# A change to a kernel

A Trainium2 kernel in Tile. Each change is traced through the code before it is run; then its result is given, and at the end why.

## The inputs

From the reference program:

~~~python
kernel_name = 'mk_conv_attn_hybrid_d4_conv_nchw96_8ba86c'
~~~

The reference program's inputs, by name, type and shape:

~~~text
x: float32 [4, 96, 64, 64]
L0_conv_ln_g: float32 [2, 96]
L0_conv_ln_b: float32 [2, 96]
L0_conv_in_w: float32 [2, 96, 384]
L0_conv_conv_w: float32 [2, 192, 4]
L0_conv_conv_b: float32 [2, 192]
L0_conv_xproj_w: float32 [2, 192, 38]
L0_conv_dt_w: float32 [2, 6, 192]
L0_conv_dt_b: float32 [2, 192]
L0_conv_A_log: float32 [2, 192, 16]
L0_conv_Dp: float32 [2, 192]
L0_conv_out_w: float32 [2, 192, 96]
L0_conv_gp_w: float32 [96, 96]
L0_conv_gp_b: float32 [96]
L0_conv_fus_w: float32 [96, 192]
L0_conv_fus_b: float32 [96]
L0_conv_bn_g: float32 [96]
L0_conv_bn_b: float32 [96]
L1_conv_conv_w: float32 [96, 1, 7, 7]
L1_conv_conv_b: float32 [96]
L1_conv_ln_g: float32 [96]
L1_conv_ln_b: float32 [96]
L1_conv_w1: float32 [96, 384]
L1_conv_b1: float32 [384]
L1_conv_w2: float32 [384, 96]
L1_conv_b2: float32 [96]
L1_conv_layer_scale: float32 [96, 1, 1]
L2_attn_Wqkv: float32 [96, 288]
L2_attn_bqkv: float32 [288]
L2_attn_Wff: float32 [96, 96]
L2_attn_bff: float32 [96]
L2_ffn_W1: float32 [384, 96]
L2_ffn_b1: float32 [384]
L2_ffn_W2: float32 [96, 384]
L2_ffn_b2: float32 [96]
L3_attn_w1: float32 [192, 96]
L3_attn_bn1_gamma: float32 [192]
L3_attn_bn1_beta: float32 [192]
L3_attn_bn1_mean: float32 [192]
L3_attn_bn1_var: float32 [192]
L3_attn_r: float32 [192, 192]
L3_attn_i: float32 [192, 192]
L3_attn_rb: float32 [192]
L3_attn_ib: float32 [192]
L3_attn_w2: float32 [96, 192]
L3_attn_bn2_gamma: float32 [96]
L3_attn_bn2_beta: float32 [96]
L3_attn_bn2_mean: float32 [96]
L3_attn_bn2_var: float32 [96]
L3_ffn_W1: float32 [384, 96]
L3_ffn_b1: float32 [384]
L3_ffn_W2: float32 [96, 384]
L3_ffn_b2: float32 [96]
~~~

## The kernel

This version passes the check below. Parts that the changes do not touch are left out, as marked.

~~~python
from contextlib import ExitStack
import numpy as np
import concourse.bass as bass
import concourse.tile as tile
from concourse import mybir
from concourse.masks import make_identity
F32 = mybir.dt.float32
F16 = mybir.dt.float16
F8 = mybir.dt.float8e5
BF16 = mybir.dt.bfloat16
AF = mybir.ActivationFunctionType
ALU = mybir.AluOpType
PSUM = bass.MemoryType.PSUM
DRAM = bass.MemoryType.DRAM
B, C, HW, L = 4, 96, 64, 4096
NT = B * L
T = 1024
NSC = L // T
MB = 512
EPS = 1e-5
DIN, NST, DTR = 192, 16, 6
HID = 384
N1, N2, NF = 128, 32, 192
ACT_EXP_LN = "natural_log_exp_and_others"
# ... lines 25 to 41 left out
class Net:
    def __init__(self, tc, ins, out):
        self.tc, self.nc, self.ins, self.out = tc, tc.nc, ins, out
    def v(self, name, j=0, w=1):
        a = V96[name][0] + j
        return self.vec[:, a : a + w]
    def v128(self, name, j=0, w=1):
        a = V128[name][0] + j
        return self.vec128[:, a : a + w]
    def rsqrt(self, pool, src, name):
        nc = self.nc
        p, n = src.shape
        r = pool.tile([p, n], F32, name=name, tag=name)
        nc.scalar.activation(r, src, AF.Sqrt, bias=self.eps[:p])
        nc.vector.reciprocal(r, r)
        return r
    def consts(self, ctx):
        tc, nc, ins = self.tc, self.nc, self.ins
        pool = ctx.enter_context(tc.tile_pool(name="const", bufs=1))
        self.cpool = pool
        self.vec = pool.tile([C, NV96], F32, name="vec")
        nc.sync.dma_start(self.vec, ins["vec96"])
        self.vec128 = pool.tile([128, NV128], F32, name="vec128")
        nc.sync.dma_start(self.vec128, ins["vec128"])
        self.ones = pool.tile([C, C], F32, name="ones")
        nc.vector.memset(self.ones, 1.0)
        self.eps = pool.tile([128, 1], F32, name="eps")
        nc.vector.memset(self.eps, EPS)
        self.ident = pool.tile([128, 128], F32, name="ident")
        make_identity(nc, self.ident)
        self.center = pool.tile([C, C], F32, name="center")
        nc.vector.tensor_scalar_add(self.center, self.ident[:C, :C], -1.0 / C)
        self.stats = pool.tile([C, NT // MB, 6], F32, name="stats")
        self.osc = pool.tile([C, 1], F32, name="osc")
        self.osh = pool.tile([C, 1], F32, name="osh")
    def layer0(self, dram, scratch):
        tc, nc, ins = self.tc, self.nc, self.ins
        x_in = ins["x"]
        with ExitStack() as ctx:
            cp = ctx.enter_context(tc.tile_pool(name="l0c", bufs=1))
            psum = ctx.enter_context(tc.tile_pool(name="l0p", bufs=2, space=PSUM))
            psum_x = ctx.enter_context(tc.tile_pool(name="l0x", bufs=2, space=PSUM))
            psum_y = ctx.enter_context(tc.tile_pool(name="l0y", bufs=2, space=PSUM))
            exp_ln = lambda: tc.keep_in_program_order(nc.scalar.preload_act_table_set(ACT_EXP_LN))
            exp_ln()
            def load(pool, name, shape, dtype=F32):
                t = pool.tile(shape, dtype, name=name)
                nc.sync.dma_start(t, ins[name])
                return t
            def small(rows, cols):
                return psum.tile([128, MB], F32, name="w_ps", tag="ps")[:rows, :cols]
            w_x = cp.tile([C + 1, 2, 4, DIN], F32, name="w_x")
            w_z = cp.tile([C + 1, 2, DIN], F32, name="w_z")
            sel_b = cp.tile([C, 4, 128], BF16, name="sel_bq")
            part = cp.tile([C, 2, C], BF16, name="partq")
            fo = cp.tile([128, 3, C], F32, name="fo")
            dp = cp.tile([128, 2, 3, 128], F32, name="dp")
            sel_r = load(cp, "sel_r", [128, 32])
            xproj = load(cp, "xproj", [128, 3, 2, 3 * 2 * NST + DTR])
            dtw = cp.tile([97 + DTR, 2, DIN], F32, name="dtw")
# ... lines 102 to 106 left out
            nega = cp.tile([128, 48], F32, name="nega")
            fbias = cp.tile([C, B], F32, name="fbias")
            pooled = cp.tile([C, B * NSC], F32, name="pooled")
            with tc.tile_pool(name="l0s", bufs=1) as wk:
# ... lines 111 to 114 left out
                one = wk.tile([1, C + 1], F32, name="one")
                nc.vector.memset(one, 1.0)
                rows = wk.tile([C + 1, 2 * 4 * DIN], F32, name="conv_taps")
# ... lines 118 to 122 left out
                bias = wk.tile([C + 1, 2, DIN], F32, name="conv_bias")
                nc.sync.dma_start(bias[C:], ins["conv_bias"])
                aug = wk.tile([C, C + 1], F32, name="aug")
                for i in range(2):
# ... lines 127 to 132 left out
                    nc.vector.tensor_add(w_x[C:, i, 3], w_x[C:, i, 3], bias[C:, i])
                    nc.vector.tensor_copy(w_z[:, i], ps[:, DIN:])
                    for p in range(3):
                        nc.vector.tensor_scalar_mul(dp[:, i, p], self.ident, self.v128("Dp", 3 * i + p))
# ... lines 137 to 143 left out
            wk = ctx.enter_context(tc.tile_pool(name="l0w", bufs=1))
            halo = cp.tile([C + 1, B, 2, 3], F32, name="halo")
            state = cp.tile([128, B, 2, 24], F32, name="state")
            n = cp.tile([C + 1, T + 3], F32, name="n")
            nc.vector.memset(n[C:], 1.0)
            dbl = cp.tile([97 + DTR, T], F32, name="dbl")
            nc.vector.memset(dbl[C:], 1.0)
            r3s = [cp.tile([C, T], BF16, name=f"r3{k}") for k in range(2)]
            for r3 in r3s:
                nc.vector.memset(r3, 0.0)
            xd = dram.tile([C, B, T], F32, name="xd")
            halves = [slice(a, a + MB) for a in range(0, T, MB)]
            AHEAD = 3
            def tile_ps(rows=C):
                return psum.tile([128, MB], F32, name="ps", tag="ps")[:rows]
            def mm(ps, w, rhs, start=True, stop=True, shift=0, **kw):
                for at in halves:
                    at_in = slice(at.start + shift, at.stop + shift)
                    nc.tensor.matmul(ps[:, at], w, rhs[:, at_in], start=start, stop=stop, **kw)
            both = [(at, slice(64 * q, 64 * q + 64)) for q, at in enumerate(halves)]
            def spread(ws, rhs, p):
                ps = tile_ps(128)
                for k, (w, shift) in enumerate(ws):
                    for at, rows in both:
                        nc.tensor.matmul(
                            ps[rows],
                            w[:, 64 * p : 64 * p + 64],
                            rhs[:, at.start + shift : at.stop + shift],
                            start=k == 0,
                            stop=k == len(ws) - 1,
                            skip_group_check=True,
                        )
                return ps
            def join(pss, w, x, start=True):
                for p in range(3):
                    for ps, (at, rows) in zip(pss, both):
                        nc.tensor.matmul(ps, w[rows, p], x[rows, p], start=start and p == 0, stop=p == 2)
            def exp_set():
                nc.scalar.preload_act_table_set(ACT_EXP_LN)
            def global_pool():
                for b in range(B):
                    for s in range(NSC):
                        xt = wk.tile([128, T + 1], F32, name="gp_x", tag="hs", bufs=9)[:C, :T]
                        nc.sync.dma_start(xt, x_in[b, :, s * T : (s + 1) * T])
                        k = b * NSC + s
                        nc.vector.reduce_sum(pooled[:, k : k + 1], xt, axis=mybir.AxisListType.X)
                    yield
                pool4 = cp.tile([C, B], F32, name="pool4")
                nc.vector.reduce_sum(pool4, pooled.rearrange("p (b s) -> p b s", b=B), axis=mybir.AxisListType.X)
                ps = small(C, B)
                nc.tensor.matmul(ps, gpw, pool4, start=True, stop=True)
                gp = cp.tile([C, B], F32, name="gp")
                nc.scalar.activation(gp, ps, AF.Relu, scale=1.0 / L, bias=self.v("gp_b"))
                yield
                ps = small(C, B)
                nc.tensor.matmul(ps, fus[:, 1, :], gp, start=True, stop=True)
                nc.scalar.activation(fbias, ps, AF.Identity, bias=self.v("fus_b"))
                yield
            def load_x(b, s, i):
                x = wk.tile([C, T], F32, name="x", tag="x", bufs=2)
                nc.sync.dma_start(x, xd[:, b] if i else x_in[b, :, s * T : (s + 1) * T])
                return x
            def first_stage(k):
                b, s, i = items[k]
                m = made[k]
                steps = {}
                def at_slot(t):
                    def keep(f):
                        steps.setdefault(t - 24, []).append(f)
                    return keep
                @at_slot(-10)
                def _():
                    m["xn"] = load_x(b, s, i)
                    if s == 0:
                        nc.gpsimd.memset(n[:, :3], 0.0)
                    else:
                        nc.gpsimd.tensor_copy(n[:, :3], halo[:, b, i])
                @at_slot(-6)
                def _():
                    m["ps"] = [tile_ps(), tile_ps()]
                    for at, ps in zip(halves, m["ps"]):
                        nc.tensor.matmul(ps, self.center, m["xn"][:, at], start=True, stop=True)
                @at_slot(-5)
                def _():
                    m["sq"] = wk.tile([C, T], F32, name="sq", tag="sq")
                    for at, ps in zip(halves, m["ps"]):
                        nc.scalar.activation(m["sq"][:, at], ps, AF.Square)
                        nc.scalar.copy(n[:C, 3 + at.start : 3 + at.stop], ps)
                @at_slot(-4)
                def _():
                    m["ps"] = [tile_ps(), tile_ps()]
                    for at, ps in zip(halves, m["ps"]):
                        nc.tensor.matmul(ps, self.ones, m["sq"][:, at], start=True, stop=True)
                @at_slot(-3)
                def _():
                    for ps in m["ps"]:
                        nc.scalar.activation(ps, ps, AF.Ln, scale=1.0 / C, bias=self.eps[:C])
                        nc.scalar.activation(ps, ps, AF.Exp, scale=-0.5)
                @at_slot(-2)
                def _():
                    for at, ps in zip(halves, m["ps"]):
                        x = n[:C, 3 + at.start : 3 + at.stop]
                        nc.vector.tensor_mul(x, x, ps)
                    if s < NSC - 1:
                        nc.gpsimd.tensor_copy(halo[:, b, i], n[:, T:])
                def parts_of(name, ws, rhs, slots, bufs):
                    def into(p, ps):
                        if p == 0:
                            m[name] = wk.tile([128, 3, MB], F32, name=name, tag=name, bufs=bufs)
                        nc.scalar.copy(m[name][:, p], ps)
                    for p, (t, out) in enumerate(slots):
                        at_slot(t)(lambda p=p: m.update({(name, p): spread(ws, rhs, p)}))
                        at_slot(out)(lambda p=p: into(p, m[name, p]))
                parts_of("xc", [(w_x[:, i, k], k) for k in range(4)], n, ((-1, 0), (0, 1), (2, 3)), 2)
                @at_slot(3)
                def _():
                    nc.scalar.activation(m["xc"], m["xc"], AF.Silu)
                    exp_set()
                nb = 6 * NST + DTR
                r3 = m["r3"] = r3s[k % 2]
                @at_slot(5)
                def _():
                    m["ps"] = [tile_ps(128), tile_ps(128)]
                    join([ps[:nb] for ps in m["ps"]], xproj[:, :, i], m["xc"])
                @at_slot(6)
                def _():
                    for at, ps in zip(halves, m["ps"]):
                        nc.scalar.copy(r3[:32, at], ps[:32])
                        nc.scalar.copy(dbl[:nb, at], ps[:nb])
                    cd = m["cd"] = dram.tile([2 * NST, T], F32, name="cd", tag="cd", bufs=2)
                    nc.sync.dma_start(cd, dbl[: 2 * NST])
                def less(r):
                    for at, ps in zip(halves, m["ps"]):
                        nc.tensor.matmul(ps[:C], part[:, r], r3[:, at], start=False, stop=True, skip_group_check=True)
                def next_part(r):
                    rows = slice(32 * r + 32, 32 * r + 64)
                    for at, ps in zip(halves, m["ps"]):
                        nc.scalar.copy(r3[rows, at], ps[rows])
                for r in range(2):
                    at_slot(7 + 2 * r)(lambda r=r: less(r))
                    at_slot(8 + 2 * r)(lambda r=r: next_part(r))
                parts_of("delta", [(dtw[:, i], 0)], dbl, ((10, 11), (10, 11), (11, 12)), 1)
                @at_slot(12)
                def _():
                    nc.scalar.activation(m["delta"], m["delta"], AF.Softplus)
                    exp_set()
                parts_of("z", [(w_z[:, i], 3)], n, ((16, 17), (16, 17), (17, 18)), 2)
                @at_slot(13)
                def _():
                    m["dd"] = dram.tile([DIN, T], F32, name="dd", tag="dd", bufs=2)
                    for at, rows in both:
                        nc.sync.dma_start(m["dd"].rearrange("(p c) t -> c p t", p=3)[:, :, at], m["delta"][rows])
                def du(p, n):
                    if p == 0:
                        m["ud"] = dram.tile([DIN, T], F32, name="ud", tag="ud", bufs=2)
                    of = slice(p, p + n)
                    u = wk.tile([128, 2, MB], F32, name="du", tag="du")[:, :n]
                    nc.gpsimd.tensor_mul(u, m["delta"][:, of], m["xc"][:, of])
                    to = m["ud"].rearrange("(p c) t -> c p t", p=3)[:, of]
                    for at, rows in both:
                        nc.sync.dma_start(to[:, :, at], u[rows])
                at_slot(14)(lambda: du(0, 1))
                at_slot(20)(lambda: du(1, 2))
                @at_slot(19)
                def _():
                    nc.scalar.activation(m["z"], m["z"], AF.Silu)
                    exp_set()
                for p in range(3):
                    for j in range(2):
                        at_slot((16, 24, 32)[p] + j)(lambda p=p, j=j: load_d(m, "dd", p, j))
                        at_slot((18, 26, 34)[p] + j)(lambda p=p, j=j: load_d(m, "ud", p, j))
                for g, t in ((0, 10), (1, 21), (3, 23), (2, 25)):
                    at_slot(t)(lambda g=g: load_c(m, g))
                at_slot(12)(lambda: load_b(m, 3))
                at_slot(15)(lambda: load_b(m, 2))
                return steps
            def load_s(made, name, row, bufs):
                t = wk.tile([128, T], F32, name=name, tag=name, bufs=bufs)
                for s4 in range(4):
                    nc.sync.dma_start(
                        t[32 * s4 : 32 * s4 + 32], made["cd"][row + s4 : row + s4 + 1].to_broadcast([32, T])
                    )
                return t
            def load_c(made, g):
                made["crep", g] = load_s(made, "crep", NST + 4 * g, 5)
            def load_b(made, g):
                made["brep", g] = load_s(made, f"brep{g}", 4 * g, g - 1)
            def load_d(made, k, p, j):
                t = wk.tile([128, T], F32, name=f"{k}b", tag=f"{k}b", bufs=4)
                row = 64 * p + 32 * j
                for s4 in range(4):
                    nc.sync.dma_start(t[32 * s4 : 32 * s4 + 32], made[k][row : row + 32])
                made[k, p, j] = t
            items = [(b, s, i) for s in range(NSC) for i in range(2) for b in range(B)]
            made = [{} for _ in items]
            eight = [(0, 0), (0, 1), (3, 0), (1, 1), (1, 0), (3, 1), (2, 0), (2, 1)]
            order = [(p, g, j) for p in range(3) for g, j in eight]
            pool_tiles = (2, 5, 7, 10, 13, 15, 18, 21)
            group_starts = (0, 3, 6, 8, 11, 14, 16, 19, 22)
            NTL = len(order)
            last = len(items) * NTL
            def on_pool(m):
                return m % NTL in pool_tiles
            def column(t):
                h, g, j = order[t]
                return (h * 2 + j) * 4 + g
            def rep(m):
                k, t = divmod(m, NTL)
                x = psum_x.tile([128, T], F32, name="rep", tag="xu")
                mm(x, sel_b[:, order[t][1], :], made[k]["r3"])
                u = psum_x.tile([128, T], F32, name="u", tag="xu")
                return x, u
            def exp(m):
                k, t = divmod(m, NTL)
                h, g, j = order[t]
                col = items[k][2] * 24 + column(t)
                if on_pool(m):
                    da = psum_x.tile([128, T], F32, name="dap", tag="xu")
                else:
                    da = wk.tile([128, T], F32, name="da", tag="da", bufs=AHEAD + 1)
                made[k]["da", t] = da
                nc.scalar.activation(da, made[k]["dd", h, j], AF.Exp, scale=nega[:, col : col + 1])
            def times_b(m):
                k, t = divmod(m, NTL)
                h, g, j = order[t]
                u = made[k]["u", t] = wk.tile([128, T], F32, name="up", tag="up", bufs=2)
                nc.gpsimd.tensor_mul(u, made[k]["ud", h, j], made[k]["brep", g])
            def scan(m, x, u):
                k, t = divmod(m, NTL)
                b, s, i = items[k]
                h, g, j = order[t]
                if on_pool(m):
                    u = made[k].pop(("u", t))
                else:
                    nc.vector.tensor_mul(u, made[k]["ud", h, j], x)
                hs = made[k]["hs", t] = wk.tile([128, T + 1], F32, name="hs", tag="hs", bufs=9)
                col = column(t)
                st = state[:, b, i, col : col + 1]
                nc.vector.tensor_tensor_scan(hs[:, 1:], made[k].pop(("da", t)), u, 0.0 if s == 0 else st, ALU.mult, ALU.add)
            def times_c(m):
                k, t = divmod(m, NTL)
                hs = made[k]["hs", t]
                nc.gpsimd.tensor_mul(hs[:, :T], hs[:, 1:], made[k]["crep", order[t][1]])
            def keep_state(m):
                k, t = divmod(m, NTL)
                b, s, i = items[k]
                col = column(t)
                if s < NSC - 1:
                    nc.scalar.copy(state[:, b, i, col : col + 1], made[k]["hs", t][:, T:])
            def start_y(k, p):
                y = made[k]["y", p] = psum_y.tile([128, MB], F32, name="y", tag="y")
                nc.tensor.matmul(y, dp[:, items[k][2], p], made[k]["xc"][:, p], start=True, stop=True)
            def sum_y(k, t0):
                for q, at in enumerate(halves):
                    for t in (t0, t0 + 1):
                        p, g, j = order[t]
# ... lines 400 to 408 left out
            def gate(k, p):
                z = made[k]["z"][:, p]
                nc.vector.tensor_mul(z, made[k]["y", p], z)
            def project(k):
                b, s, i = items[k]
                pss = made[k]["out"] = [tile_ps(), tile_ps()]
                for at, ps in zip(halves, pss):
                    w = fus[:, 0] if i else self.ident[:C, :C]
                    nc.tensor.matmul(ps, w, made[k]["x"][:, at], start=True, stop=False)
                join(pss, fo if i else out_w, made[k]["z"], start=False)
            def finish(k):
                b, s, i = items[k]
                o = wk.tile([C, T], F32, name="o", tag="sq")
                a = b * L + s * T
                for at, ps in zip(halves, made[k]["out"]):
                    if i == 0:
                        nc.scalar.copy(o[:, at], ps)
                    else:
                        nc.scalar.activation(o[:, at], ps, AF.Identity, bias=fbias[:, b : b + 1])
                        nc.vector.bn_stats(self.stats[:, (a + at.start) // MB, :], o[:, at])
                nc.sync.dma_start(scratch[:, a : a + T] if i else xd[:, b], o)
                made[k].clear()
            b_slots = {2: 5, 4: 7, 7: 10, 9: 13, 12: 15, 15: 18, 18: 21, 23: NTL + 2}
            engines = {mybir.EngineType.PE, mybir.EngineType.DVE, mybir.EngineType.Activation, mybir.EngineType.Pool}
            with tc.manual_schedule(engines=engines):
                gp = global_pool()
                stages = [first_stage(k) for k in range(len(items))]
                first = min(stages[0])
                for m in range(first, last + 17):
                    k, t = divmod(m, NTL)
                    if 0 <= m < last:
                        scan(m, *xu)
                    if 0 <= m + 1 < last:
                        if on_pool(m + 1):
                            exp(m + 1)
                        elif (t + 1) % NTL in group_starts:
                            xu = rep(m + 1)
                    if 0 <= m + AHEAD < last and not on_pool(m + AHEAD):
                        exp(m + AHEAD)
                    if 1 <= m <= last:
                        times_c(m - 1)
                    if 3 <= m < last + 3:
                        keep_state(m - 3)
                    if -1 <= m and t in b_slots and m - t + b_slots[t] < last:
                        times_b(m - t + b_slots[t])
                    for k0 in range(max(k - 1, 0), min(k + 1, len(items))):
                        at = m - NTL * k0
                        for p in range(3):
                            if at == 8 * p + 3:
                                start_y(k0, p)
                            if at - 8 * p in (4, 6, 8, 10):
                                sum_y(k0, at - 4)
                            if at == 8 * p + 11:
                                gate(k0, p)
                        if at == 34:
                            made[k0]["x"] = load_x(*items[k0])
                        if at == 39:
                            project(k0)
                        if at == 40:
                            finish(k0)
                    for k0 in range(max(k - 1, 0), min(k + 3, len(items))):
                        for f in stages[k0].get(m - NTL * k0, ()):
                            f()
                    if m in (-20, -17, -14, -11, 13, 14):
                        next(gp)
            mv = cp.tile([C, 2], F32, name="mv")
            nc.vector.bn_aggr(mv, self.stats)
            r = self.rsqrt(cp, mv[:, 1:2], "bn_r")
            nc.vector.tensor_mul(self.osc, r, self.v("bn_g"))
            nc.vector.tensor_mul(r, mv[:, 0:1], self.osc)
            nc.vector.tensor_sub(self.osh, self.v("bn_b"), r)
    def consts2(self, wk, small):
        tc, nc, ins = self.tc, self.nc, self.ins
        pool = self.pool2
        def load(name, shape, dtype=F32):
            t = pool.tile(shape, dtype, name=name)
            nc.sync.dma_start(t, ins[name])
            return t
        self.c_w1 = load("c_w1", [C, HID])
        self.c_w2 = load("c_w2", [128, 3, C])
        self.c_b1 = pool.tile([128, 3], F32, name="c_b1s")
        ps = small(128, 4)
# ... lines 491 to 496 left out
        ls = wk.tile([128, C], F32, name="ls_row")
# ... lines 498 to 500 left out
        self.c_b2 = pool.tile([C, 1], F32, name="c_b2s")
# ... lines 502 to 507 left out
        for k in ("f2", "f3"):
            a = wk.tile([C, HID], F32, name="w1raw", tag="raww1")
            nc.sync.dma_start(a, ins[f"{k}_w1"])
            w1 = pool.tile([C, HID], F8, name=f"{k}w1q")
            nc.vector.tensor_copy(w1, a, saturate=False)
            a = wk.tile([128, 3, C], F32, name="w2raw", tag="raww2")
            nc.sync.dma_start(a, ins[f"{k}_w2"])
            w2 = pool.tile([128, 3, C], F8, name=f"{k}w2q")
            nc.vector.tensor_copy(w2, a, saturate=False)
            b1 = pool.tile([128, 3], F32, name=f"{k}b1q")
            b2 = pool.tile([C, 1], F32, name=f"{k}b2q")
            for b, src in ((b1, self.v128(f"{k}_b1", 0, 3)), (b2, self.v(f"{k}_b2"))):
                q = wk.tile(list(b.shape), F8, name="bq", tag=f"bq{b.shape[0]}{k}")
# ... lines 521 to 524 left out
        rows = wk.tile([C + 1, 4, NF], F32, name="bn1_rows")
        nc.sync.dma_start(rows, ins["bn1_rows"].partition_broadcast(C + 1))
        s1 = wk.tile([C + 1, NF], F32, name="bn1_s")
# ... lines 528 to 531 left out
        shift = wk.tile([C + 1, NF], F32, name="bn1_b")
# ... lines 533 to 535 left out
        self.s2 = pool.tile([C, 1], F32, name="bn2_s")
        nc.vector.tensor_mul(self.s2, r, self.v("g2"))
        self.b2 = pool.tile([C, 1], F32, name="bn2_b")
        nc.vector.tensor_mul(self.b2, self.s2, self.v("m2"))
        nc.vector.tensor_sub(self.b2, self.v("be2"), self.b2)
        raw = wk.tile([C, NF], F32, name="a_w2raw")
        nc.sync.dma_start(raw, ins["a_w2"])
        gain = wk.tile([C, C], F32, name="bn2_d")
        nc.vector.tensor_scalar_mul(gain, self.ident[:C, :C], self.s2)
        self.a_w2 = pool.tile([C, 2, C], F32, name="a_w2s")
# ... lines 546 to 553 left out
    def layer1(self, scratch, t):
        tc, nc, ins = self.tc, self.nc, self.ins
        NR = L // 128
        GC = 4
        engines = {mybir.EngineType.PE, mybir.EngineType.DVE, mybir.EngineType.Activation, mybir.EngineType.Pool}
        with ExitStack() as ctx:
            xpool = ctx.enter_context(tc.tile_pool(name="l1x", bufs=1))
            xt = xpool.tile([128, C, B, NR + 4], F32, name="xt")
            cb = xpool.tile([C, 1], F32, name="cb")
            with (
                tc.manual_schedule(engines=engines),
                tc.tile_pool(name="l1a", bufs=1) as wk,
                tc.tile_pool(name="l1ap", bufs=1, space=PSUM) as psum,
            ):
                for at in (slice(0, 2), slice(NR + 2, NR + 4)):
                    nc.gpsimd.memset(xt[:, :, :, at], 0.0)
                def tokens(b, s):
                    at = slice(b * L + s * T, b * L + (s + 1) * T)
                    o = wk.tile([C, T], F32, name="o", tag="o", bufs=3)
                    nc.sync.dma_start(o, scratch[:, at])
                    xr = wk.tile([C, T], F32, name="xr", tag="xr", bufs=3)
                    nc.sync.dma_start(xr, ins["x"][b, :, s * T : (s + 1) * T])
                    nc.scalar.activation(o, o, AF.Identity, scale=self.osc, bias=self.osh)
                    nc.vector.tensor_add(t[:, at], o, xr)
                def turn(b, s):
                    for h in range(2):
                        ps = psum.tile([128, 4, C], F32, name="xt_ps", tag="xt", bufs=4)
                        for d in range(4):
                            a = b * L + s * T + (4 * h + d) * 128
                            nc.tensor.matmul(ps[:, d], t[:, a : a + 128], self.ident[:C, :C], start=True, stop=True)
                        r = 2 + s * (T // 128) + 4 * h
                        dst = xt[:, :, b, r : r + 4].rearrange("p c r -> p r c")
                        if h:
                            nc.vector.tensor_copy(dst, ps)
                        else:
                            nc.scalar.copy(dst, ps)
# ... lines 590 to 595 left out
                ps = psum.tile([128, 4, C], F32, name="cb_ps", tag="xt", bufs=4)[:C, 0, :1]
                nc.tensor.matmul(ps, self.center, self.v("c_b"), start=True, stop=True)
                nc.vector.tensor_copy(cb, ps)
                def load(g):
                    w = wk.tile([128, GC, 4, 128], F32, name="band", tag="band", bufs=3)
                    nc.sync.dma_start(w, ins["band"][g])
                    return w
                def outer(g):
                    x2 = wk.tile([128, 2 * GC, B, NR], F32, name="x2", tag="x2", bufs=3)
                    at = slice(g * 2 * GC, (g + 1) * 2 * GC)
                    nc.gpsimd.tensor_copy(x2[:64], xt[:64, at, :, 4:])
                    nc.gpsimd.tensor_copy(x2[64:], xt[64:, at, :, :NR])
                    return x2
                def small(rows, cols):
                    ps = psum.tile([128, 4, C], F32, name="w_ps", tag="xt", bufs=4)
                    return ps.rearrange("p a c -> p (a c)")[:rows, :cols]
                x2 = [outer(0)]
                for g in range(C // GC):
# ... lines 614 to 618 left out
                    ps = psum.tile([128, GC, B, NR], F32, name="cv_ps", tag="cv", bufs=4)
# ... lines 620 to 631 left out
            wk = ctx.enter_context(tc.tile_pool(name="l1w", bufs=1))
            psum = ctx.enter_context(tc.tile_pool(name="l1p", bufs=1, space=PSUM))
            acc, sq, xc, g = {}, {}, {}, {}
            def back(i):
                ps = psum.tile([C, 4, 128], F32, name="tp_ps", tag="tp")
                b, r = divmod(4 * i, NR)
                for d in range(4):
                    nc.tensor.matmul(ps[:, d], xt[:, :, b, 2 + r + d], self.ident, start=True, stop=True)
                acc[i] = wk.tile([C, MB], F32, name="acc", tag="acc", bufs=5)
                nc.vector.tensor_copy(acc[i], ps.rearrange("p r n -> p (r n)"))
            def centered(i):
                ps = psum.tile([C, MB], F32, name="xc_ps", tag="ln", bufs=2)
                nc.tensor.matmul(ps, self.center, acc.pop(i), start=True, stop=True)
                sq[i] = wk.tile([C, MB], F32, name="sq", tag="sq", bufs=6)
                nc.scalar.activation(sq[i], ps, AF.Square, bias=cb)
                xc[i] = wk.tile([C, MB], F32, name="xc", tag="xc", bufs=9)
                nc.vector.tensor_scalar_add(xc[i], ps, cb)
            def normed(i):
                ps = psum.tile([C, MB], F32, name="v_ps", tag="ln", bufs=2)
                nc.tensor.matmul(ps, self.ones, sq.pop(i), start=True, stop=True)
                rs = wk.tile([C, MB], F32, name="rs", tag="rs", bufs=3)
                nc.scalar.activation(rs, ps, AF.Ln, scale=1.0 / C, bias=self.eps[:C])
                nc.scalar.activation(rs, rs, AF.Exp, scale=-0.5)
                nc.gpsimd.tensor_mul(xc[i], xc[i], rs)
            def hidden(i):
                g[i] = wk.tile([128, 3, MB], F32, name="g", tag="g", bufs=3)
                n = xc.pop(i)
                for m in range(3):
                    ps = psum.tile([128, MB], F32, name="g_ps", tag="g", bufs=4)
                    nc.tensor.matmul(ps, self.c_w1[:, m * 128 : (m + 1) * 128], n, start=True, stop=True)
                    nc.scalar.activation(g[i][:, m, :], ps, AF.Gelu, bias=self.c_b1[:, m : m + 1])
            def out(i):
                ps = psum.tile([C, MB], F32, name="m_ps", tag="m")
                for m in range(3):
                    nc.tensor.matmul(ps, self.c_w2[:, m, :], g[i][:, m, :], start=m == 0, stop=m == 2)
                g.pop(i)
                td = t[:, i * MB : (i + 1) * MB]
                nc.vector.scalar_tensor_tensor(td, ps, self.c_b2, td, ALU.add, ALU.add)
# ... lines 670 to 690 left out
    def norm_steps(self, t, wk, psum):
        nc = self.nc
        xc, sq, rs = {}, {}, {}
        def center(i):
            a = i * MB % NT
            xc[i] = psum.tile([C, MB], F32, name="xc_ps", tag="xc", bufs=3)
            nc.tensor.matmul(xc[i], self.center, t[:, a : a + MB], start=True, stop=True)
            sq[i] = wk.tile([C, MB], F32, name="sq", tag="sq", bufs=3)
            nc.scalar.activation(sq[i], xc[i], AF.Square)
        def scale(i):
            ps = psum.tile([C, MB], F32, name="v_ps", tag="v")
            nc.tensor.matmul(ps, self.ones, sq.pop(i), start=True, stop=True)
            r = rs[i] = wk.tile([C, MB], F32, name="rs", tag="rs", bufs=3)
            nc.scalar.activation(r, ps, AF.Ln, scale=1.0 / C, bias=self.eps[:C])
            nc.scalar.activation(r, r, AF.Exp, scale=-0.5)
        def norm(i, out, **kw):
            nc.vector.tensor_mul(out, xc.pop(i), rs.pop(i), **kw)
        return center, scale, norm
    def layer2(self, t, h3):
        tc, nc = self.tc, self.nc
        NB = L // MB
        n = B * NB
        engines = {mybir.EngineType.PE, mybir.EngineType.DVE, mybir.EngineType.Activation, mybir.EngineType.Pool}
        with ExitStack() as ctx:
            wk = ctx.enter_context(tc.tile_pool(name="l2w", bufs=1))
            psum = ctx.enter_context(tc.tile_pool(name="l2p", bufs=1, space=PSUM))
# ... lines 717 to 722 left out
            for k in range(2):
                h = wk.tile([C + 1, L], F32, name=f"h{k}")
# ... lines 725 to 727 left out
            def block(i):
                b, s = divmod(i, NB)
                return hs[b % 2][:, s * MB : (s + 1) * MB]
            def turn(i):
                h = block(i)
                ps = psum.tile([128, 4, C + 1], F32, name="ht_ps", tag="ht")
                for d in range(4):
                    nc.tensor.matmul(
                        ps[:, d], h[:, d * 128 : (d + 1) * 128], self.ident[: C + 1, : C + 1], start=True, stop=True
                    )
                ht[i] = wk.tile([128, 4, C + 1], F32, name="ht", tag="hts", bufs=2)
                nc.scalar.copy(ht[i], ps)
            def products(i):
                b, s = divmod(i, NB)
                if s == 0:
                    gram[b] = psum.tile([C + 1, C + 1], F32, name="gram", tag="gram")
                h = ht.pop(i)
                for d in range(4):
                    nc.tensor.matmul(
                        gram[b], h[:, d], h[:, d], start=s == 0 and d == 0, stop=s == NB - 1 and d == 3
                    )
            def small(w, x, rows, name):
                ps = psum.tile([C + 1, C], F32, name="small_ps", tag="small")[:rows]
                nc.tensor.matmul(ps, w, x, start=True, stop=True)
                r = wk.tile([C + 1, C], F32, name=name, tag=name, bufs=2)[:rows]
                return r, ps
            def weights(b):
                m = {}
                def one():
                    m["g"] = wk.tile([C + 1, C + 1], F32, name="grams", tag="grams")
                    nc.scalar.copy(m["g"], gram.pop(b))
                def two():
                    m["p"], ps = small(m["g"], self.wkv[:, :C], C + 1, "gk")
                    nc.scalar.copy(m["p"], ps)
                def three():
                    m["m"], ps = small(self.wkv[:, C:], m["p"], C, "kv")
                    nc.vector.tensor_mul(m["m"], ps, self.mask)
                def four():
                    m["w"], ps = small(m["m"], self.wff, C, "mw")
                    nc.scalar.copy(m["w"], ps)
                def five():
                    g[b], ps = small(self.wqt, m["w"], C + 1, "g")
                    nc.scalar.copy(g[b], ps)
                return [one, two, three, four, five]
            def out(i):
                ps = psum.tile([C, MB], F32, name="o_ps", tag="o")
                nc.tensor.matmul(ps, g[i // NB], block(i), start=True, stop=True)
                td = t[:, i * MB : (i + 1) * MB]
                nc.vector.scalar_tensor_tensor(td, ps, self.v("bff"), td, ALU.add, ALU.add)
# ... lines 777 to 809 left out
    def ffn_steps(self, k, t, wk, psum, tags, out=None):
# ... lines 811 to 813 left out
        def xq(i):
            x[i] = wk.tile([C, MB], F8, name="xq", tag="xq", bufs=2)
            return x[i]
        def hidden(i):
            xi = x.pop(i)
            q = hq[i] = wk.tile([128, 3, MB], F8, name="hq", tag="hq", bufs=3)
            for m in range(3):
                ps = psum.tile([128, MB], F32, name="h_ps", tag=tags[m])
                nc.tensor.matmul(ps, w1[:, m * 128 : (m + 1) * 128], xi, start=True, stop=True)
                y = wk.tile([128, MB], F16, name="y", tag="y", bufs=4)
                nc.scalar.copy(y, ps)
                y2 = wk.tile([128, MB], F16, name="y2", tag="y2", bufs=4)
                nc.vector.tensor_scalar(y2, y, b1[:, m : m + 1], 0.0, ALU.add, ALU.max)
                nc.gpsimd.tensor_copy(q[:, m, :], y2, saturate=False)
        def project(i):
            ps = psum.tile([C, MB], F32, name="y_ps", tag=tags[3])
            q = hq.pop(i)
            for m in range(3):
                nc.tensor.matmul(ps, w2[:, m, :], q[:, m], start=m == 0, stop=m == 2)
            z = wk.tile([C, MB], F16, name="z", tag="z", bufs=2)
            nc.vector.tensor_copy(z, ps)
            z2 = wk.tile([C, MB], F16, name="z2", tag="z2", bufs=2)
            nc.vector.tensor_scalar_add(z2, z, b2)
            td = t[:, i * MB : (i + 1) * MB]
            nc.gpsimd.tensor_add(td, td, z2)
            if out is not None:
                b, s = divmod(i, L // MB)
                nc.sync.dma_start(out[b, :, s * MB : (s + 1) * MB], td)
        return hidden, project, xq
    def qffn(self, t, k, out):
# ... lines 844 to 846 left out
        with ExitStack() as ctx:
            wk = ctx.enter_context(tc.tile_pool(name=f"{k}w", bufs=2))
            psum = ctx.enter_context(tc.tile_pool(name=f"{k}p", bufs=1, space=PSUM))
# ... lines 850 to 864 left out
    def fourier(self, dram, t, h):
        tc, nc, ins = self.tc, self.nc, self.ins
        CG, G, K1 = 24, 6, 65
        PER = CG // G
        units = [(b, half) for b in range(B) for half in range(2)]
        its = [(u, g) for u in range(len(units)) for g in range(0, CG, G)]
        with ExitStack() as ctx:
            wk = ctx.enter_context(tc.tile_pool(name="fw", bufs=1))
            pln = ctx.enter_context(tc.tile_pool(name="fp", bufs=1, space=PSUM))
# ... lines 874 to 877 left out
            def misc(rows):
                return pln.tile([128, MB], F32, name="m_ps", tag="m", bufs=2)[:rows]
            def norm1(b, a, kept):
                ps = misc(C)
                x = t[:, b * L + a : b * L + a + MB]
                nc.tensor.matmul(ps, self.ones, x, start=True, stop=True)
                nc.vector.scalar_tensor_tensor(h[:C, a : a + MB], ps, -1.0 / C, x, ALU.mult, ALU.add)
                kept[a] = wk.tile([C, MB], F32, name="ln_sq", tag="sq", bufs=2)
                nc.scalar.activation(kept[a], h[:C, a : a + MB], AF.Square)
            def norm2(a, kept):
                ps = misc(C)
                nc.tensor.matmul(ps, self.ones, kept.pop(a), start=True, stop=True)
                rs = wk.tile([C, MB], F32, name="ln_rs", tag="rs")
                nc.scalar.activation(rs, ps, AF.Ln, scale=1.0 / C, bias=self.eps[:C])
                nc.scalar.activation(rs, rs, AF.Exp, scale=-0.5)
                nc.gpsimd.tensor_mul(h[:C, a : a + MB], h[:C, a : a + MB], rs)
            def norm(b):
                kept = {}
                steps = [lambda a=a: norm1(b, a, kept) for a in range(0, L, MB)]
                steps2 = [lambda a=a: norm2(a, kept) for a in range(0, L, MB)]
                order = steps[:1]
                for one, two in zip(steps[1:], steps2):
                    order += [one, two]
                return order + steps2[-1:]
            def w1(b, n):
                if n == 0:
                    for half in range(2):
                        hh[2 * b + half] = wk.tile([N1, CG, N2, 4], F32, name="hh", tag="hh", bufs=3)
# ... lines 906 to 914 left out
            def over_n1(i):
                u, g = its[i]
                ps = pln.tile([128, 2, MB], F32, name="s1_ps", tag="s1")
# ... lines 918 to 921 left out
                for k in range(2):
                    p = wk.tile([128, G, 2, K1], F32, name=f"p{k}", tag=f"p{k}")
# ... lines 924 to 929 left out
                f[i] = wk.tile([128, 2, G, K1], F32, name="f", tag="f", bufs=2)
                for r in range(2):
                    nc.gpsimd.tensor_add(f[i][:, r], pp[0][:, :, r, :], pp[1][:, :, 1 - r, :])
            def over_n2(i):
# ... lines 934 to 937 left out
                xr, xi = (pln.tile([128, MB], F32, name=f"x{r}_ps", tag=f"x{r}")[:, : G * K1] for r in "ri")
# ... lines 939 to 942 left out
                ec = wk.tile([128, 2, G, K1], F32, name="ec", tag="ec")
# ... lines 944 to 949 left out
                v = av[i] = wk.tile([128, 4, G, K1], F32, name="av", tag="av", bufs=2)
# ... lines 951 to 958 left out
            def fold(i):
# ... lines 960 to 962 left out
                z = zz[i] = wk.tile([128, G, 3, K1 - 1], F32, name="zz", tag="zz", bufs=2)
                if g == 0:
                    z64[u] = wk.tile([128, 2, CG], F32, name="z64", tag="z64", bufs=2)
# ... lines 966 to 973 left out
            def over_k2(i):
                u, g = its[i]
                z = zz.pop(i)
                if g == 0:
                    bt[u] = wk.tile([N1, N2, C], F32, name="bt", tag="bt", bufs=2)
                for e in range(0, G, 3):
                    ps = pln.tile([N1, 3, 128], F32, name="i1_ps", tag="i1", bufs=2)
# ... lines 981 to 988 left out
            def row64(u):
                ps = misc(CG)[:, :128]
                for k in range(2):
                    nc.tensor.matmul(ps, z64[u][:, k], self.dft64[:, k], start=k == 0, stop=k == 1)
                r = wk.tile([CG, N2, 4], F32, name="r64", tag="r64", bufs=2)
                nc.scalar.copy(r, ps.rearrange("p (n c) -> p n c", c=4))
                d = dram.tile([1, N2 * C], F32, name="d64", tag="d64", bufs=2)
                nc.sync.dma_start(d.rearrange("o (n g c) -> g (o n) c", n=N2, c=4), r)
                nc.sync.dma_start(bt[u][64:65].rearrange("p n c -> p (n c)"), d)
            def over_k1(u, n, kept):
                gt = wk.tile([N1, 4, N1], F32, name="gt", tag="gt", bufs=2)
                nc.sync.dma_start(gt, ins["idft"][:, n : n + 4])
                ps = misc(C).rearrange("p (n a) -> p n a", n=4)
                for d in range(4):
                    nc.tensor.matmul(ps[:, d], bt[u][:, n + d], gt[:, d], start=True, stop=True)
                kept[u, n] = wk.tile([C, MB], F32, name="ys", tag="ys", bufs=2)
                nc.scalar.copy(kept[u, n], ps.rearrange("p n a -> p (n a)"))
            def w2(u, n, kept):
                b, half = units[u]
                ps = misc(C)
                nc.tensor.matmul(ps, self.a_w2[:, half, :], kept.pop((u, n)), start=True, stop=True)
                ps = ps.rearrange("p (n a) -> p n a", n=4)
                td = ft[b][:, n : n + 4]
                if half == 0:
                    nc.vector.scalar_tensor_tensor(td, ps, self.b2, td, ALU.add, ALU.add)
                else:
                    nc.vector.tensor_add(td, td, ps)
# ... lines 1016 to 1055 left out
def build(tc, ins, out):
    net = Net(tc, ins, out)
    with ExitStack() as ctx:
        dram = ctx.enter_context(tc.tile_pool(name="dram", bufs=1, space=DRAM))
        scratch = dram.tile([C, NT], F32, name="scratch")
        net.consts(ctx)
        net.layer0(dram, scratch)
        net.pool2 = ctx.enter_context(tc.tile_pool(name="const2", bufs=1))
        tp = ctx.enter_context(tc.tile_pool(name="t", bufs=1))
        t = tp.tile([C, NT], F32, name="t")
        net.layer1(scratch, t)
        with tc.tile_pool(name="h3", bufs=1) as hp:
            h = hp.tile([C + 1, L], F32, name="h")
# ... lines 1069 to 1071 left out
def _parts(a):
    return np.concatenate([np.moveaxis(a.reshape(3, 64, *a.shape[1:]), 0, 1)] * 2)
# ... lines 1074 to 1113 left out
def _bands(w):
    y, x = np.meshgrid(np.arange(2), np.arange(HW), indexing="ij")
    y, x = y.reshape(-1), x.reshape(-1)
    dx = x[:, None] - x[None] + 3
    bands = np.zeros((C, 4, 128, 128), np.float32)
    for k, pairs in enumerate(((-1,), (0,), (1,), (-2, 2))):
        for j in pairs:
            dy = 2 * j + y[:, None] - y[None] + 3
            p, q = np.nonzero((dy >= 0) & (dy < 7) & (dx >= 0) & (dx < 7))
            bands[:, k, p, q] = w[:, dy[p, q], dx[p, q]]
    return bands.reshape(C // 4, 4, 4, 128, 128).transpose(0, 3, 1, 2, 4)
def _lay_out(i):
# ... lines 1126 to 1143 left out
    for k, v in (("rd", np.diagonal(a["r"])), ("id", np.diagonal(a["i"])), ("rb", a["rb"]), ("ib", a["ib"])):
        v128[k] = np.tile(v.reshape(48, 4).T, (32, 1))
# ... lines 1146 to 1181 left out
def kernel(**inputs):
# ... lines 1183 to 1186 left out
    ins = {
        k: nc.dram_tensor(f"in_{k}", v.shape, mybir.dt.from_np(v.dtype), kind="ExternalInput").ap()
        for k, v in arrays.items()
    }
    out = nc.dram_tensor("out", (B, C, L), F32, kind="ExternalOutput").ap()
# ... lines 1192 to 1196 left out
~~~

## The check

Each version is built for the chip and then run in the instruction-level simulator with its race detector on. The run must end, and the outputs must be finite and agree with the reference within bounds. A version can fail by a data race, a semaphore race, a deadlock, NaN or inf, wrong values, a read of memory that it has not written, or a refusal by the build. The simulator fills memory that was never written with NaN and refuses most reads of bytes that still belong to an earlier tile. Tile gives a tile its slot at its first write; tiles of one tag take their slots in the order in which the code first writes them, while other ready work may be reordered; a deadlock over slots is found when the kernel is built.

## Change 1, to the kernel above

~~~diff
--- before.py
+++ after.py
@@ -211,35 +211,35 @@
                     def keep(f):
                         steps.setdefault(t - 24, []).append(f)
                     return keep
-                @at_slot(-10)
+                @at_slot(-11)
                 def _():
                     m["xn"] = load_x(b, s, i)
                     if s == 0:
                         nc.gpsimd.memset(n[:, :3], 0.0)
                     else:
                         nc.gpsimd.tensor_copy(n[:, :3], halo[:, b, i])
-                @at_slot(-6)
+                @at_slot(-7)
                 def _():
                     m["ps"] = [tile_ps(), tile_ps()]
                     for at, ps in zip(halves, m["ps"]):
                         nc.tensor.matmul(ps, self.center, m["xn"][:, at], start=True, stop=True)
-                @at_slot(-5)
+                @at_slot(-6)
                 def _():
                     m["sq"] = wk.tile([C, T], F32, name="sq", tag="sq")
                     for at, ps in zip(halves, m["ps"]):
                         nc.scalar.activation(m["sq"][:, at], ps, AF.Square)
                         nc.scalar.copy(n[:C, 3 + at.start : 3 + at.stop], ps)
-                @at_slot(-4)
+                @at_slot(-5)
                 def _():
                     m["ps"] = [tile_ps(), tile_ps()]
                     for at, ps in zip(halves, m["ps"]):
                         nc.tensor.matmul(ps, self.ones, m["sq"][:, at], start=True, stop=True)
-                @at_slot(-3)
+                @at_slot(-4)
                 def _():
                     for ps in m["ps"]:
                         nc.scalar.activation(ps, ps, AF.Ln, scale=1.0 / C, bias=self.eps[:C])
                         nc.scalar.activation(ps, ps, AF.Exp, scale=-0.5)
-                @at_slot(-2)
+                @at_slot(-3)
                 def _():
                     for at, ps in zip(halves, m["ps"]):
                         x = n[:C, 3 + at.start : 3 + at.stop]
@@ -254,7 +254,7 @@
                     for p, (t, out) in enumerate(slots):
                         at_slot(t)(lambda p=p: m.update({(name, p): spread(ws, rhs, p)}))
                         at_slot(out)(lambda p=p: into(p, m[name, p]))
-                parts_of("xc", [(w_x[:, i, k], k) for k in range(4)], n, ((-1, 0), (0, 1), (2, 3)), 2)
+                parts_of("xc", [(w_x[:, i, k], k) for k in range(4)], n, ((-2, 0), (-1, 1), (1, 3)), 2)
                 @at_slot(3)
                 def _():
                     nc.scalar.activation(m["xc"], m["xc"], AF.Silu)
@@ -287,23 +287,23 @@
                 def _():
                     nc.scalar.activation(m["delta"], m["delta"], AF.Softplus)
                     exp_set()
-                parts_of("z", [(w_z[:, i], 3)], n, ((16, 17), (16, 17), (17, 18)), 2)
+                parts_of("z", [(w_z[:, i], 3)], n, ((12, 13), (13, 14), (13, 14)), 3)
                 @at_slot(13)
                 def _():
                     m["dd"] = dram.tile([DIN, T], F32, name="dd", tag="dd", bufs=2)
                     for at, rows in both:
                         nc.sync.dma_start(m["dd"].rearrange("(p c) t -> c p t", p=3)[:, :, at], m["delta"][rows])
-                def du(p, n):
+                def du(p):
                     if p == 0:
                         m["ud"] = dram.tile([DIN, T], F32, name="ud", tag="ud", bufs=2)
-                    of = slice(p, p + n)
-                    u = wk.tile([128, 2, MB], F32, name="du", tag="du")[:, :n]
+                    of = slice(p, p + 1)
+                    u = wk.tile([128, 1, MB], F32, name="du", tag="du")
                     nc.gpsimd.tensor_mul(u, m["delta"][:, of], m["xc"][:, of])
                     to = m["ud"].rearrange("(p c) t -> c p t", p=3)[:, of]
                     for at, rows in both:
                         nc.sync.dma_start(to[:, :, at], u[rows])
-                at_slot(14)(lambda: du(0, 1))
-                at_slot(20)(lambda: du(1, 2))
+                for p in range(3):
+                    at_slot(14 + 3 * p)(lambda p=p: du(p))
                 @at_slot(19)
                 def _():
                     nc.scalar.activation(m["z"], m["z"], AF.Silu)
@@ -314,7 +314,7 @@
                         at_slot((18, 26, 34)[p] + j)(lambda p=p, j=j: load_d(m, "ud", p, j))
                 for g, t in ((0, 10), (1, 21), (3, 23), (2, 25)):
                     at_slot(t)(lambda g=g: load_c(m, g))
-                at_slot(12)(lambda: load_b(m, 3))
+                at_slot(19)(lambda: load_b(m, 3))
                 at_slot(15)(lambda: load_b(m, 2))
                 return steps
             def load_s(made, name, row, bufs):
@@ -327,7 +327,7 @@
             def load_c(made, g):
                 made["crep", g] = load_s(made, "crep", NST + 4 * g, 5)
             def load_b(made, g):
-                made["brep", g] = load_s(made, f"brep{g}", 4 * g, g - 1)
+                made["brep", g] = load_s(made, f"brep{g}", 4 * g, 1)
             def load_d(made, k, p, j):
                 t = wk.tile([128, T], F32, name=f"{k}b", tag=f"{k}b", bufs=4)
                 row = 64 * p + 32 * j
@@ -418,23 +418,26 @@
                 join(pss, fo if i else out_w, made[k]["z"], start=False)
             def finish(k):
                 b, s, i = items[k]
-                o = wk.tile([C, T], F32, name="o", tag="sq")
-                a = b * L + s * T
+                o = made[k]["x"]
                 for at, ps in zip(halves, made[k]["out"]):
                     if i == 0:
                         nc.scalar.copy(o[:, at], ps)
                     else:
                         nc.scalar.activation(o[:, at], ps, AF.Identity, bias=fbias[:, b : b + 1])
-                        nc.vector.bn_stats(self.stats[:, (a + at.start) // MB, :], o[:, at])
+                a = b * L + s * T
                 nc.sync.dma_start(scratch[:, a : a + T] if i else xd[:, b], o)
-                made[k].clear()
+            def keep_stats(k):
+                b, s, i = items[k]
+                a = b * L + s * T
+                for at in halves:
+                    nc.vector.bn_stats(self.stats[:, (a + at.start) // MB, :], made[k]["x"][:, at])
             b_slots = {2: 5, 4: 7, 7: 10, 9: 13, 12: 15, 15: 18, 18: 21, 23: NTL + 2}
             engines = {mybir.EngineType.PE, mybir.EngineType.DVE, mybir.EngineType.Activation, mybir.EngineType.Pool}
             with tc.manual_schedule(engines=engines):
                 gp = global_pool()
                 stages = [first_stage(k) for k in range(len(items))]
                 first = min(stages[0])
-                for m in range(first, last + 17):
+                for m in range(first, last + 19):
                     k, t = divmod(m, NTL)
                     if 0 <= m < last:
                         scan(m, *xu)
@@ -464,12 +467,14 @@
                             made[k0]["x"] = load_x(*items[k0])
                         if at == 39:
                             project(k0)
-                        if at == 40:
+                        if at == 41:
                             finish(k0)
+                        if at == 42 and items[k0][2]:
+                            keep_stats(k0)
                     for k0 in range(max(k - 1, 0), min(k + 3, len(items))):
                         for f in stages[k0].get(m - NTL * k0, ()):
                             f()
-                    if m in (-20, -17, -14, -11, 13, 14):
+                    if m in (-20, -17, -14, -11, 15, 16):
                         next(gp)
             mv = cp.tile([C, 2], F32, name="mv")
             nc.vector.bn_aggr(mv, self.stats)
~~~

### Trace

1. Diff inventory, in order.
 - Slots -10, -6, -5, -4, -3, -2 become -11, -7, -6, -5, -4, -3: `n`, `halo`, tags `x`, `sq`, PSUM tag `ps`.
 - `xc` slots become (-2,0), (-1,1), (1,3): `ps`, `n`.
 - `z` slots become (12,13), (13,14), (13,14), with 3 buffers instead of 2.
 - `du` handles one p per call at 14, 17, 20; its tile is `[128, 1, MB]`.
 - `load_b(m, 3)` moves from 12 to 19; `brep3` gets 1 buffer.
 - `finish` writes into `made[k]["x"]` and no longer clears the dict; `bn_stats` moves to `keep_stats`.
 - The loop ends at `last + 19`; `finish` is at 41, `keep_stats` at 42; the pool steps are at m = 15, 16.

2. Time base: `steps.setdefault(t - 24, [])` puts slot t of item k at m = 24k + t - 24. In one m the order is scan work, then `project`/`finish`, then stage steps with k0 ascending, then `next(gp)`. Equal slots keep registration order.

3. Does the loop still reach every step? `first` is -11-24 = -35. There k = -2, t = 13, and `range(max(k - 1, 0), min(k + 3, ...))` gives item 0. For item 5, m = 85, k = 3, and item 5 is k+2: included. The last `keep_stats` is item 31 at 744+42 = 786 = last+18, inside `last + 19`; there k = 32 and the k0 range holds only 31. The `times_b` guard is false for m >= last, since m-t >= 768. Nothing is dropped.

4. PSUM tag `ps`: two one-bank buffers. By phase (m mod 24) the users are:
 - 17: two center tiles, last read at 18.
 - 19: two `ones` tiles, ACT at 20, DVE at 21.
 - 22: xc p0, read at 0; 23: xc p1, read at 1; 1: xc p2, which takes p0's buffer, freed at 0; read at 3.
 - 5: two join tiles, held through `next_part` at 10.
 - 10: delta p0 and p1, registered after `next_part(1)`; read at 11. 11: delta p2, registered after those reads; read at 12.
 - 12: z p0 takes delta p1's buffer, freed at 11. 13: z p0 is copied out first, then z p1 takes the buffer freed at 12 and z p2 the one z p0 just left. Reads at 14.
 - 15: two `project` tiles, read by `finish` at 41, phase 17.

 Does the center step at phase 17 ask for banks before `finish` has read them? The `if at == 41: finish(k0)` loop precedes the stage loop in the same m, so both ACT reads come earlier in program order, and they depend on `project` (and, for i == 1, on `fbias`), which comes earlier still. There is no cycle, and never more than two live tiles. PSUM totals 2 + 4 + 2 = 8 banks as before.

5. Pool steps at m = 15 and 16: `small(C, B)` also takes `ps`. At m = 15 item 1's z was copied out at m = 14. Item 0's `project` is at m = 39, and item 2's center tiles come at m = 17. Each pool tile is consumed by its activation in the same call. `fbias` is written at 16; its first reader is item 4's finish at 96+41 = 137. Six `next` calls meet six yields.

6. `n` is one buffer. Item k+1's slot -11 is item k's slot 13, where z p1 and p2 read `n` with shift 3, columns 3 and up; the Pool write is columns 0:3. Item k's last xc read, which does use columns 0:3, is at slot 1. The wide rewrite, slot -6 of k+1, is item k's 18, after z's last matmul at 13. The normalising multiply at -3 precedes xc p0 at -2. `halo` is saved at -3 and read eight items later. Tile's tracked dependencies order the engines along this program order.

7. Is `z` overwritten while `project` needs it? z(k) is first written at relative -11 and last read at 39. z(k+3) starts at 61, while z(k+2) starts at 37 and does overlap. Three live tiles are needed and three buffers are given. Silu stays at 19, after the last copy at 14, and the first gate is at relative 11.

8. `xc`: relative -24 to the last `start_y` at 19; the tile two items on starts at 24. `delta`: last read in `du(2)` at slot 20; the next item writes it at 35. Both close.

9. `du`: all three p are covered. u[rows] is [64,1,512] and `to[:, :, at]` is [64,1,512]: matching shapes. Loads of `ud` are at 18, 26, 34 (+j), after writes at 14, 17, 20. The single u buffer makes Pool wait for the preceding two stores, which rely on no later Pool instruction. The `ud` DRAM tile two items on starts at relative 38, after the last load at 11.

10. `brep3` with one buffer: is the old copy still in use when reloaded? Group 3 sits at pool tiles 2, 5, 10, 13, 18, 21. `b_slots` calls tile 2 at relative -1 and tile 21 at relative 18. Load is at -5, and the next item's load is at 19, after 18. Item 0 loads at m = -5, before m = -1. `brep2` was already one buffer: tiles 7 and 15 called at 4 and 12, reload at 15. `cd` is written at slot 6 and its last load is at 25; the tile two items later starts at 54.

11. `finish` in place: `project` at 39 reads `made[k]["x"]` on PE, then ACT overwrites it at 41. That is a write after read on one tracked tile, likewise after the load DMA. The store follows the writes, and `bn_stats` at 42 only reads. Tag `x` has two buffers: x lives from phase 10 to 18 plus its store, xn from 13 to 17. The next x load at phase 10 finds both due for release without depending on anything later. `xd[:, b]` is stored at 24k+41 and read by item k+4 at 24k+61. `keep_stats` keeps the index, the 512 width and the i == 1 filter.

12. Removing `made[k].clear()`: could references hold buffers? `hs` has 9 buffers yet 24 entries per item remained in the dict before, so release follows accessors. The body of `sum_y` is partly left out; its calls end at relative 26.

13. Activation sets: Silu at 3 and 19 and Softplus at 12 are each followed by `exp_set()`. Ln and Exp now fall at phase 20, after the phase-19 restore. The Trainium skill's ScalarE page lists exp and ln together in that set.

14. Space per partition: z +6144, du -2048, brep3 -4096: net 0 bytes.

15. Weighing: no fault was found. The riskiest new access is the in-place `finish`, together with its banks reused at phase 17; the k0 loop ahead of the stage loop, and the tracked `x` tile, close it. The forecast is a pass, with residual doubt in builder behaviour over slots.

Verdict before the run: it passes the check (chance of passing: 91 in 100).

### Result

The version passed the check.

## Why change 1 passed

A near version deadlocked:

~~~text
DeadlockException: Deadlock detected!
Tile w_ps_731 (needed by I-732, InstMatmult from kernel.py::194) is waiting for a slot of tag 'ps' of pool 'l0p' (bufs=2); all of that tag's slots are held by ps_717, ps_720.
Tile ddb_802 (needed by I-803, InstDMACopy from kernel.py::335) is waiting for a slot of tag 'ddb' (without tag= or offset=, a tile's tag is its name) of pool 'l0w' (bufs=4); all of that tag's slots are held by ddb_486, ddb_610, ddb_628, ddb_784.
Tile brep3_852 (needed by I-853, InstDMACopy from kernel.py::323) is waiting for a slot of tag 'brep3' (without tag= or offset=, a tile's tag is its name) of pool 'l0w' (bufs=1); all of that tag's slots are held by brep3_408.
[cut]
~~~

From that version to this one:

~~~diff
--- before.py
+++ after.py
@@ -475,5 +475,5 @@
                         for f in stages[k0].get(m - NTL * k0, ()):
                             f()
-                    if m in (-20, -17, -14, -11, 13, 14):
+                    if m in (-20, -17, -14, -11, 15, 16):
                         next(gp)
             mv = cp.tile([C, 2], F32, name="mv")
~~~

The tightest place is tag `ps` of pool `l0p`, with two slots, shared by the stage tiles and by `small(C, B)` in `global_pool`. The new z slots `((12, 13), (13, 14), (13, 14))` put z p1 and z p2 of item 1 in both slots at m = 13, and their ACT copies come only at m = 14.

In the near version `next(gp)` also ran at m = 13, after those spreads. Its `w_ps` then needed a slot. The message shows `w_ps_731` waiting while `ps_717` and `ps_720` hold both, likely z p1 and z p2. The Relu that reads `w_ps` precedes the freeing copies in ACT's manual order, so it waits for the matmul, the matmul for a slot, and the slot for copies behind the Relu. The `ddb` and `brep3` waits are likely downstream of that stall.

`if m in (-20, -17, -14, -11, 15, 16)` asks after the copies at m = 14 and before item 2's center tiles at m = 17. The kernel before the change was safe at 13 and 14 because its delta p2 was read at 12 and its z began at 16.

The deciding rule comes from the message and the code: a tile waits for a slot of its tag, and `manual_schedule` keeps engine order. The near version gave no program, so nothing reached a chip.

The trace in hindsight. The forecast was right. Step 5 decided it: the pool tiles at m = 15 and 16 fall between the z copies at m = 14 and the center tiles at m = 17. Step 4 supplies the two-slot account that makes this hold, including both z tiles taken at 13 and read at 14. The closing step ranked the in-place `finish` and phase 17 as riskiest, whereas the near run shows the pool steps were the place that broke. The result settles the doubt over slot handling at build. Step 12 left part of `sum_y` unseen, and its release claim rests on the earlier dict keeping more entries than buffers.

To carry over. When a software-pipelined stage moves to earlier slots, recount every other user of its PSUM tag, including rarely called helpers such as `global_pool`, and check that each asks for a slot only after the reads that free one precede it in the fixed engine order.
